# A change to a kernel

A Trainium2 kernel in raw Bass. Each change is traced through the code before it is run; then its result is given, and at the end why.

## The inputs

From the reference program:

~~~python
kernel_name = 'mk_flamingo_gated_d2_seqx_r8_b8f67b'
~~~

The reference program's inputs, by name, type and shape:

~~~text
x: float32 [4, 256, 256]
ctx_2048: float32 [4, 1601, 256]
g_xattn: float32 [2]
g_ffn: float32 [2]
L0_xattn_ln_w: float32 [256]
L0_xattn_ln_b: float32 [256]
L0_xattn_wq: float32 [2048, 256]
L0_xattn_wq_scale: float32 []
L0_xattn_q_in_scale: float32 [256]
L0_xattn_wqx: float32 [2048, 256]
L0_xattn_wqx_scale: float32 []
L0_xattn_qx_in_scale: float32 [256]
L0_xattn_wk: float32 [1024, 256]
L0_xattn_wk_scale: float32 []
L0_xattn_k_in_scale: float32 [256]
L0_xattn_wv: float32 [1024, 256]
L0_xattn_wv_scale: float32 []
L0_xattn_v_in_scale: float32 [256]
L0_xattn_w_kv_x: float32 [2048, 256]
L0_xattn_qln_w: float32 [128]
L0_xattn_qln_b: float32 [128]
L0_xattn_kln_w: float32 [128]
L0_xattn_kln_b: float32 [128]
L0_xattn_qxln_w: float32 [128]
L0_xattn_qxln_b: float32 [128]
L0_xattn_kxln_w: float32 [128]
L0_xattn_kxln_b: float32 [128]
L0_xattn_wproj: float32 [256, 4096]
L0_xattn_proj_w_scale: float32 []
L0_xattn_proj_in_scale: float32 []
L0_xattn_proj_smooth: float32 [4096]
L0_ffn_Wg: float32 [8, 256]
L0_ffn_W1: float32 [8, 128, 256]
L0_ffn_W2: float32 [8, 256, 128]
L0_ffn_W3: float32 [8, 128, 256]
L0_ffn_bias: float32 [8]
L1_xattn_Wq: float32 [256, 256]
L1_xattn_Wk: float32 [256, 256]
L1_xattn_Wv: float32 [256, 256]
L1_ffn_pweight: float32 [256, 256, 4]
L1_ffn_nweight: float32 [256, 256, 4]
L1_ffn_exps: float32 [4]
L1_ffn_bexps: float32 [4]
L1_ffn_mask_weight: float32 [4]
L1_ffn_scale: float32 [1]
L1_ffn_pbias: float32 [256, 4]
L1_ffn_nbias: float32 [256, 4]
L1_ffn_biasscale: float32 [1]
~~~

## The kernel

This version passes the check below. Parts that the changes do not touch are left out, as marked.

~~~python
import itertools
from contextlib import ExitStack
import concourse.bass as bass
from concourse import mybir
F32 = mybir.dt.float32
BF16 = mybir.dt.bfloat16
I16 = mybir.dt.int16
ALU = mybir.AluOpType
ACT = mybir.ActivationFunctionType
AX = mybir.AxisListType
P = 128
B, S, H = 4, 256, 256
SC = 1601
IC = H // P
NT = B * S // P
TB = S // P
D = 128
G = 8
HPG = 2
NQ = TB * HPG
KT = (SC + P - 1) // P
TAIL = SC - (KT - 1) * P
NGB = G * B
SELFC = KT * P
PCOLS = SELFC + S
KC = SC + S
KCOLS = KC + 2
KTILES = KT + TB
HALVES = ((0, 1024), (1024, PCOLS))
WCOLS = 2 * HPG * D + 4 * D
CQ, CQX, CK, CKX, CV, CVX = 0, 256, 512, 640, 768, 896
STAGE = 2 * IC * SC + 4 * IC * S
FF, NE = 128, 8
EH = NE // 2
NH1, D1 = 32, 8
HQ, R = NH1 // 4, 4 * D1
VC = D1 + 1
NBITS = 4
FP8_MAX = 448.0
EPS5, EPS6 = 1e-5, 1e-6
ROUND_F8 = 1.5 * 2.0 ** 20
LEAST_BITS, ROUND_BITS = 0x3C80, 0x0A40
ROUND_INT = 1.5 * 2.0 ** 23
NCH = 2 * G * HPG
WIDE = 8 * H
THREE = ((0, 0), (0, 1), (1, 0))
SQG = 4
SQC = (KC + P - 1) // P
SQW = P * SQC // SQG
RSC = KC + 15
BEFORE = 2 * STAGE + 2 * IC * WCOLS + 2 * SQG * SQW + 2 * SQW + 3 * 1024 + 2 * 2 * NQ * P + 2 * KCOLS + 2 * KTILES * D + 388
REST = (B - 1) * S
COLS = ["ln_w", "ln_b", "s_q", "s_qx", "s_k", "s_v"]
DCOLS = ["qln_w", "qln_b", "qxln_w", "qxln_b", "kxln_w", "kxln_b", "kln_w", "kln_b"]
SCAL = ["wq", "wqx", "wk", "wv", "pw", "pin", "gx0", "gx1", "gf0", "gf1", "scale", "bscale"]
KINDS = (("q", "wq", CQ, 256), ("qx", "wqx", CQX, 256), ("k", "wk", CK, 128), ("v", "wv", CV, 128))
QX, K, Q, V = (CQX, 256, 1), (CK, 128, 2), (CQ, 256, 0), (CV, 128, 3)
KX = (CKX, 128, None)
SEMS = """
x_in x_rest const_in w_in0 w_in1 ctx_in0 ctx_in1 ctx_in2 w_out wq_out ctx_out xq_out0 xq_out1
ident_zero ident_done mhalf_done w_sum w_cent gate_tanh consts_ready
ln_stats ln_aggr ln_eps ln_rs ln_out xw_turned xw_done
w_hi w_hi_pool w_lo_dve w_lo_pool ctx_hi ctx_lo_dve ctx_lo_pool
xq_scaled xq_step xq_added xq_done
ld_k ld_q ld_v ld_xq rs_row rs_in0 rs_in1
pa_full k_sq k_bias k_lo sums_out sums_in kr_pow v_hi v_lo st_done mv_done rs_pow nm_done normed
q_hi q_t32 q_lo pw_in pw_last pw_hi pw_lo acc_done
bank_full mm negmax exp_s sum_read p_pad p_hi p_lo s_hi s_lo
pt0_in0 pt0_in1 pt1_in0 pt1_in1 tv_done pv_free clipped y_exp y_mag y_add yq_done
wp_in0 wp_in1 wp_hi wp_lo proj_added
fw_tanh fw_coef fw_step
ffn_in ln2_turned ln2_hi ln2_lo ln2_x32 gate_full gate_exp rank_done route_step
# ... lines 73 to 79 stand in the diff
class Mem:
    pass
def w_view(t, c0):
    if c0 < CK:
        at, width, c = 2 * 2 * IC * D, 2 * HPG * D, c0
    elif c0 < CV:
        at, width, c = 0, 2 * D, c0 - CK
    else:
        at, width, c = 2 * 2 * IC * D + 2 * IC * 2 * HPG * D, 2 * D, c0 - CV
    return t[:, at:at + 2 * IC * width].rearrange("p (a i c) -> p a i c", a=2, i=IC)[:, :, :, c:]
def build(nc, A, out):
    m = Mem()
    whole = ExitStack()
    with whole:
        s = {n: whole.enter_context(nc.semaphore(n)) for n in SEMS}
        m.A, m.out = A, out
        m.w_split = nc.dram_tensor("w_split", (G, P, 2 * IC * WCOLS), BF16, kind="Internal").ap()
        m.context_d = nc.dram_tensor("context_d", (B, P, 2 * IC * SC), BF16, kind="Internal").ap()
        m.inputs_d = nc.dram_tensor("inputs_d", (B, P, 4 * IC * S), BF16, kind="Internal").ap()
        m.rs_d = nc.dram_tensor("rs_d", (2, P, SQC), F32, kind="Internal").ap()
        allocate(nc, m, whole)
        block = whole.enter_context(nc.Block())
        block.sync(lambda e: sp_program(e, m, s))
        block.gpsimd(lambda e: pool_program(e, m, s))
        block.vector(lambda e: dve_program(e, m, s))
        block.scalar(lambda e: act_program(e, m, s))
        block.tensor(lambda e: pe_program(e, m, s))
def allocate(nc, m, whole):
    def sb(ctx, name, shape, dt):
        return ctx.enter_context(nc.sbuf_tensor(name, shape, dt))
    def ps(name, shape, dt):
        return whole.enter_context(nc.psum_tensor(name, shape, dt))
    m.x = sb(whole, "x", [P, NT, H], F32)
    m.ident = sb(whole, "ident", [P, P], F32)
    m.mhalf = sb(whole, "mhalf", [P, 64], F32)
    m.cols = sb(whole, "cols", [P, len(COLS) * IC], F32)
    m.dcols = sb(whole, "dcols", [P, len(DCOLS)], F32)
    m.scal = sb(whole, "scal", [P, len(SCAL)], F32)
    m.gate = sb(whole, "gate", [P, 4], F32)
    m.rank = sb(whole, "rank", [P, NT, NE], F32)
    m.ones = sb(whole, "ones", [P, R], F32)
    m.wg = sb(whole, "wg", [P, IC, NE], F32)
    m.brow = sb(whole, "brow", [P, NE], F32)
    m.rsmc = sb(whole, "rsmc", [P, 2 * G * HPG], F32)
    m.st = sb(whole, "st", [P, NT, 6], F32)
    m.mv = sb(whole, "mv", [P, NT, 2], F32)
    m.rs = sb(whole, "rs", [P, NT], F32)
    m.l1_ffn_w = sb(whole, "l1_ffn_w", [P, 2, IC, H], BF16)
    m.l1_ffn_b = sb(whole, "l1_ffn_b", [P, H], F32)
    m.xr = sb(whole, "xr", [P, IC, REST], F32)
    m.ex = sb(whole, "ex", [P, IC, S], BF16)
    m.y32 = sb(whole, "y32", [P, IC, S], F32)
    m.xq = [sb(whole, f"xq{i}", [P, IC, S], BF16) for i in range(4)]
    m.score = ps("score", [P, 4 * 512], F32)
    m.tbs = ps("tb", [P, 2 * 512], F32)
    m.tb = [m.tbs[:, i * 512:(i + 1) * 512] for i in range(2)]
    m.pv = ps("pv", [P, 512], F32)
    m.pa = ps("pa", [P, 512], F32)
    with ExitStack() as attn:
        m.acc = sb(attn, "acc", [P, NT, H], F32)
        m.smc = sb(attn, "smc", [P, 2 * G * HPG], F32)
        m.wsum = [sb(attn, f"wsum{i}", [P, IC, 2], F32) for i in range(2)]
        m.rin = sb(attn, "rin", [P, 4 * IC], F32)
        m.win = sb(attn, "win", [P, 4 * IC], F32)
        with ExitStack() as c:
            sb(c, "free_start", [P, BEFORE], BF16)
            m.wf = [sb(c, "wf0", [P, IC, WCOLS], F32), None]
            sb(c, "free_keys", [P, 2 * 2 * NQ * P + 2 * KCOLS - 2 * IC * WCOLS], BF16)
            sb(c, "free_scores", [P, 2 * PCOLS], F32)
            m.cf = [sb(c, "cf0", [P, SC], F32), None]
            m.xn = sb(c, "xn", [P, NT, H], F32)
            sb(c, "free_values", [P, RSC + KTILES * D - SC - NT * H], F32)
            m.cf[1] = sb(c, "cf1", [P, SC], F32)
            sb(c, "free_prob", [P, PCOLS - SC], F32)
            sb(c, "free_prob1", [P, 2 * PCOLS], BF16)
            m.xw = sb(c, "xw", [P, IC, S], F32)
            sb(c, "free_turned", [P, IC, NT * P - S], F32)
            m.wf[1] = sb(c, "wf1", [P, IC, WCOLS], F32)
            m.wo = sb(c, "wo", [P, 2 * IC * WCOLS], BF16)
        with ExitStack() as c:
            m.stage = [sb(c, f"stage{i}", [P, STAGE], BF16) for i in range(2)]
            m.wsb = sb(c, "wsb", [P, 2 * IC * WCOLS], BF16)
            m.sq = sb(c, "sq", [P, SQG * SQW], F32)
            m.sqs = sb(c, "sqs", [P, SQW], F32)
            m.kn = [sb(c, f"kn{i}", [P, 512], F32) for i in range(2)]
            m.t32 = sb(c, "t32", [P, 512], F32)
            qt, kk, vv = [None, None], [None, None], [None, None]
            qt[0] = sb(c, "QT0", [P, 2, 2, NQ * P], BF16)
            kk[0] = sb(c, "KK0", [P, 2, KCOLS], BF16)
            vv[0] = sb(c, "VV0", [P, 2, KTILES, D], BF16)
            sb(c, "free_mid", [P, 194], F32)
            qt[1] = sb(c, "QT1", [P, 2, 2, NQ * P], BF16)
            kk[1] = sb(c, "KK1", [P, 2, KCOLS], BF16)
            m.S32 = [sb(c, f"S32_{i}", [P, PCOLS], F32) for i in range(2)]
            m.rsb = [m.x[:, :, :].rearrange("p t d -> p (t d)")[:, 0:RSC], sb(c, "rsb1", [P, RSC], F32)[:, :]]
            vv[1] = sb(c, "VV1", [P, 2, KTILES, D], BF16)
            m.QT, m.KK, m.VV = qt, kk, vv
            m.PB = [sb(c, f"PB{i}", [P, 2 * PCOLS], BF16) for i in range(2)]
            m.PT = [sb(c, f"PT{i}", [P, 2 * KTILES, 2 * P], BF16) for i in range(2)]
            m.catq = [sb(c, f"catq{i}", [P, 2 * NQ * P], BF16) for i in range(2)]
            m.wpr = sb(c, "wpr", [P, 2 * HPG * H], F32)
            m.wpb = sb(c, "wpb", [P, 2, 2 * HPG * H], BF16)
            m.ast = [sb(c, f"a_st{i}", [P, 4, 6], F32) for i in range(2)]
            m.amv = [sb(c, f"a_mv{i}", [P, 4, 2], F32) for i in range(2)]
            m.ars = [sb(c, f"a_rs{i}", [P, 4], F32) for i in range(2)]
            m.anm = [sb(c, f"a_nm{i}", [P, 4], F32) for i in range(2)]
            m.ssc = sb(c, "ssc", [P, SQC], F32)
            m.rr = sb(c, "rr", [P, SQC], F32)
            m.mxp = [sb(c, f"mxp{i}", [P, 1], F32) for i in range(2)]
            m.mx = [sb(c, f"mx{i}", [P, 2], F32) for i in range(2)]
            m.nmx = [sb(c, f"nmx{i}", [P, 2], F32) for i in range(2)]
            m.sums = [sb(c, f"sums{i}", [P, 2], F32) for i in range(2)]
            m.rsum = [sb(c, f"rsum{i}", [P, 2], F32) for i in range(2)]
            m.yq = [sb(c, f"yq{i}", [P, 512], BF16) for i in range(2)]
            m.ye = sb(c, "ye", [P, 512], BF16)
            m.ym = [sb(c, f"ym{i}", [P, 512], BF16) for i in range(2)]
            m.yt = sb(c, "yt", [P, 512], F32)
            m.rawh = sb(c, "rawh", [P, IC, 512], F32)[:, :, :]
        m.woh = flat(m.acc[:, NT // 2:, :]).bitcast(BF16)
        with ExitStack() as c:
            m.raw = [sb(c, f"raw{i}", [P, WIDE], F32) for i in range(2)]
            sb(c, "free_stage0", [P, STAGE - 4 * WIDE], BF16)
            m.w13 = sb(c, "w13", [P, 2, 2, IC, NE * FF], BF16)
            sb(c, "free_stage1", [P, STAGE - 4 * WIDE], BF16)
            m.w2 = sb(c, "w2", [P, 2, NE, H], BF16)
            m.f_xn = sb(c, "f_xn", [P, NT, H], F32)
            m.f_xT = sb(c, "f_xT", [P, 2, IC, NT * P], BF16)
            m.f_x32 = sb(c, "f_x32", [P, IC, NT * P], F32)
            m.route = {n: sb(c, "r_" + n, [P, NT, NE], F32) for n in (
                "ex", "sig", "s1", "eq", "key", "oh", "oh2", "ew")}
            m.route["rank"] = m.rank
            m.r_mx = sb(c, "r_mx", [P, NT], F32)
            m.f_th = [sb(c, f"f_th{i}", [P, 512], F32) for i in range(2)]
            m.f_g = [sb(c, f"f_g{i}", [P, 512], F32) for i in range(2)]
            sb(c, "free_small", [P, 3 * NE], F32)
            m.f_gT = [m.raw[0][:, :].bitcast(BF16)[:, i * 1024:(i + 1) * 1024].rearrange("p (a c) -> p a c", a=2)
                      for i in range(2)]
            m.w1 = sb(c, "l1_w", [P, 2, IC, 3 * H], BF16)
            stg = [sb(c, "l1_ctx0", [P, IC, 2, SC], BF16), None]
            qb = [sb(c, "QB0", [P, HQ, S], BF16), None]
            kt = [sb(c, "KT1_0", [P, HQ, KT * P], BF16), None]
            v1 = [sb(c, "V1_0", [P, KT, NH1, VC], F32), None]
            m.l1_xn = sb(c, "l1_xn", [P, TB, H], F32)
            m.l1_xT = sb(c, "l1_xT", [P, 2, IC, P], BF16)
            m.l1_st = sb(c, "l1_st", [P, TB, 6], F32)
# ... lines 225 to 230 stand in the diff
            m.l1_stack = [sb(c, f"l1_stack{i}", [P, NH1, 4, D1], BF16) for i in range(2)]
            m.praw = [sb(c, f"praw{i}", [P, WIDE], F32) for i in range(2)]
            m.b_pb = sb(c, "b_pb", [P, H, NBITS], F32)
            m.b_nb = sb(c, "b_nb", [P, H, NBITS], F32)
            m.b_bits = sb(c, "b_bits", [P, 3, NBITS], F32)
            m.b_w32 = sb(c, "b_w32", [P, IC, H], F32)
            m.b_coef = sb(c, "b_coef", [P, NBITS], F32)
            m.g_xn = sb(c, "g_xn", [P, TB, H], F32)
            m.g_xT = sb(c, "g_xT", [P, 2, IC, TB * P], BF16)
            m.OS = [sb(c, f"l1_O{i}", [P, S], F32) for i in range(2)]
            m.den = sb(c, "l1_den", [P, TB, 4], F32)
            m.att = sb(c, "l1_att", [P, TB, 4, D1], F32)
        with ExitStack() as c:
            stg[1] = sb(c, "l1_ctx1", [P, IC, 2, SC], BF16)
            qb[1] = sb(c, "QB1", [P, HQ, S], BF16)
            kt[1] = sb(c, "KT1_1", [P, HQ, KT * P], BF16)
            v1[1] = sb(c, "V1_1", [P, KT, NH1, VC], F32)
            m.P1 = [sb(c, f"P1_{i}", [P, 4 * S], F32) for i in range(4)]
        m.stg, m.QB, m.KT1, m.V1 = stg, qb, kt, v1
def col(m, n, ic):
    at = COLS.index(n) * IC + ic
    return m.cols[:, at:at + 1]
def dcol(m, n):
    return m.dcols[:, DCOLS.index(n):DCOLS.index(n) + 1]
def sc(m, n):
    return m.scal[:, SCAL.index(n):SCAL.index(n) + 1]
def flat(t):
    return t.rearrange("p a b -> p (a b)")
QUANT = (1, 2, 0, 3)
SCALES_AT = {11: (8,), 12: (9, 10), 13: (11,), 16: (12,), 17: (13,), 18: (14,), 19: (15,)}
STARTS_AT = {(11, "B"): 8, (12, "B"): 9, (13, "A"): 10, (13, "D"): 11, (16, "B"): 12, (17, "B"): 13, (18, "B"): 14, (19, "B"): 15}
ENDS_AT = {(12, "A"): 8, (12, "D"): 9, (13, "B"): 10, (14, "A"): 11, (17, "A"): 12, (18, "A"): 13, (19, "A"): 14, (20, "A"): 15}
ROUNDS_OUT = {13: (8, 9), 14: (10, 11), 18: (12,), 19: (13,), 20: (14,), 21: (15,)}
def raw_weights(m, g, c0, width):
    if g < 2:
        return m.wf[g][:, :, c0:c0 + width]
    return m.rawh[:, :, c0 % 512:c0 % 512 + width]
def split_weights(m, g, c0, width):
    if g == 0:
        return w_view(m.wsb, c0)[:, :, :, 0:width]
    if g == 1:
        return w_view(m.wo, c0)[:, :, :, 0:width]
    if c0 < CK:
        return m.woh.rearrange("p (a i c) -> p a i c", a=2, i=IC)[:, :, :, c0:c0 + width]
    at = (c0 - CK) // 256 * 1024
    return m.woh[:, at:at + 1024].rearrange("p (a i c) -> p a i c", a=2, i=IC)[:, :, :, c0 % 256:c0 % 256 + width]
def parts_of(g):
    return (QX, K, Q, V) if g < 2 else (V, KX, K, QX, Q)
def wait_weights(e, s, g, c0):
    if g < 2:
        e.wait_ge(s[f"w_in{g}"], 16)
    else:
        e.wait_ge(s[f"w_in{int(c0 < CK)}"], 16 * g)
def wait_split(e, s, g, keys):
    e.wait_ge(s["w_hi"], parts_before(g + 1) if not keys else parts_before(g) + 6)
    e.wait_ge(s["w_hi_pool"], plain_before(g + 1))
    e.wait_ge(s["w_lo_dve"], parts_before(g + 1) if not keys else parts_before(g) + 6)
    e.wait_ge(s["w_lo_pool"], plain_before(g + 1))
def parts_before(g):
    return 8 * min(g, 2) + 10 * max(g - 2, 0)
def plain_before(g):
    return 4 * min(g, 2) + 2 * max(g - 2, 0)
def wait_stored(e, s, g, keys):
    if g > 2:
        e.wait_ge(s["wq_out"], 16 * (g - 2))
    if not keys:
        e.wait_ge(s["w_out"], 32 * g)
PIECES = ((0, 0, SC), (1, 0, 801), (1, 801, SC))
def ctx_half(m, b, ic):
    o = 2 * ic * SC
    return m.stage[b % 2][:, o:o + 2 * SC].rearrange("p (a s) -> p a s", a=2)
def ctx_piece(m, b, i):
    ic, a, z = PIECES[i]
    if i == 0:
        raw = m.stage[b % 2][:, 2 * SC:4 * SC].bitcast(F32)
    elif i == 1:
        raw = m.rawh.rearrange("p i c -> p (i c)")[:, 0:z - a]
    elif b == 2:
        raw = flat(m.acc[:, NT // 2:, :])[:, 0:z - a]
    else:
# ... lines 311 to 317 left out
    at = 2 * IC * SC + QUANT[j % 4] * IC * S
# ... lines 319 to 371 left out
    at = QUANT[j % 4] * IC * S
# ... lines 373 to 390 left out
def pool_layernorm(e, m, s, k, eps, a=0, b=NT):
    e.wait_ge(s["ln_aggr"], k + 1)
    e.tensor_scalar(m.rs[:, a:b], m.mv[:, a:b, 1], eps, None, ALU.add).then_inc(s["ln_eps"], 1)
    e.wait_ge(s["ln_eps"], k + 1)
    e.tensor_tensor(m.rs[:, a:b], m.rs[:, a:b], m.mhalf[:, 0:b - a], ALU.pow).then_inc(s["ln_rs"], 1)
def pool_both_norms(e, m, s, k, a, b):
    e.wait_ge(s["ln_aggr"], k + 1)
    e.tensor_scalar(m.rs[:, a:b], m.mv[:, a:b, 1], 1.0 + EPS5, EPS5 * EPS5, ALU.mult, ALU.add).then_inc(s["ln_eps"], 1)
    e.wait_ge(s["ln_eps"], k + 1)
    e.tensor_tensor(m.rs[:, a:b], m.rs[:, a:b], m.mhalf[:, 0:b - a], ALU.pow).then_inc(s["ln_rs"], 1)
# ... lines 401 to 424 left out
def pool_prologue(e, m, s):
    e.memset(m.mhalf[:, :], -0.5).then_inc(s["mhalf_done"], 1)
# ... lines 427 to 431 left out
    for k in range(NE):
        i = e.memset(m.rank[:, :, k:k + 1], float(NE - k))
# ... lines 434 to 459 left out
def dve_sum_weights(e, m, s, g):
    keys = raw_weights(m, g, CK, 2 * D)
    wait_weights(e, s, g, CK)
    for ic in range(IC):
        i = e.tensor_reduce(m.wsum[g % 2][:, ic, :], keys[:, ic, :].rearrange("p (k d) -> p k d", k=2), AX.X, ALU.add)
    i.then_inc(s["w_sum"], 1)
def dve_centre_weights(e, m, s, g):
    e.wait_ge(s["w_sum"], g + 1)
    for ic in range(IC):
        keys = raw_weights(m, g, CK, 2 * D)[:, ic, :].rearrange("p (k d) -> p k d", k=2)
        i = e.scalar_tensor_tensor(keys, m.wsum[g % 2][:, ic, :].unsqueeze(2).broadcast_to([P, 2, D]), -1.0 / D, keys,
                                   ALU.mult, ALU.add)
# ... lines 472 to 487 left out
def dve_round_start(e, m, s, j):
    y, ex = quantised(m, j), m.ex[:, :, :].bitcast(I16)
# ... lines 490 to 494 left out
    e.tensor_scalar(ex, y.bitcast(I16), 0x7F80, None, ALU.bitwise_and).then_inc(s["xq_step"], 1)
    e.wait_ge(s["xq_step"], 3 * j + 2)
    e.tensor_scalar(ex, ex, LEAST_BITS, ROUND_BITS, ALU.max, ALU.add).then_inc(s["xq_step"], 1)
def dve_round_add(e, m, s, j):
    e.wait_ge(s["xq_step"], 3 * j + 3)
    e.tensor_tensor(m.y32[:, :, :], quantised(m, j), m.ex[:, :, :], ALU.add).then_inc(s["xq_added"], 1)
# ... lines 501 to 507 left out
def dve_norm_weighted(e, m, s, rest, ic):
    width = REST if rest else S
    at = TB * P * IC + ic * REST if rest else ic * S
    e.wait_ge(s["xw_turned"], IC * (rest + 1))
    e.tensor_scalar((m.xr if rest else m.xw)[:, ic, :], m.score[:, at:at + width], col(m, "ln_w", ic), col(m, "ln_b", ic),
                    ALU.mult, ALU.add).then_inc(s["xw_done"], 1)
# ... lines 514 to 520 left out
        at = COLS.index("s_" + kind) * IC
# ... lines 522 to 561 left out
        at = slice(k * D, (k + 1) * D)
# ... lines 563 to 569 left out
        at = slice(k * D, (k + 1) * D)
# ... lines 571 to 592 left out
    at = SCAL.index("gx0")
# ... lines 594 to 628 left out
CHUNKS = [(1, t, P) for t in range(KT - 1)] + [(1, KTILES - 1, TAIL)] + [(0, KT - 1 + t, P) for t in range(TB)]
# ... lines 630 to 644 left out
    at = ORDER.index(what)
# ... lines 646 to 664 left out
    at = SLOT[what] - 3
    if it >= NGB:
        it, at = it - 1, SLOT["PR"]
    elif at < 0:
        it, at = it - 1, at + len(SLOTS)
# ... lines 670 to 673 left out
    before = SLOTS[at][-1]
# ... lines 675 to 686 left out
def sp_attention(e, m, s):
# ... lines 688 to 706 left out
    def row_out(it):
# ... lines 708 to 712 left out
        e.dma_start(m.rs_d[it % 2], m.rr[:, :]).then_inc(s["rs_row"], 16)
# ... lines 714 to 787 left out
def pool_attention(e, m, s):
    def query_norm(it, i):
# ... lines 790 to 794 left out
        e.tensor_scalar(m.ars[i][:, :], m.amv[i][:, :, 1], EPS5, 1.0, ALU.add, ALU.mult).then_inc(s["rs_pow"], 1)
        e.wait_ge(s["rs_pow"], 2 * c + 1)
        e.tensor_tensor(m.ars[i][:, :], m.ars[i][:, :], m.mhalf[:, 0:4], ALU.pow).then_inc(s["rs_pow"], 1)
# ... lines 798 to 810 left out
    def key_norm(it):
# ... lines 812 to 816 left out
        e.tensor_tensor(m.rr[:, :], m.ssc[:, :], m.mhalf[:, 0:SQC], ALU.pow).then_inc(s["kr_pow"], 1)
# ... lines 818 to 836 left out
    def add_magnitudes(k):
# ... lines 838 to 842 left out
        e.tensor_tensor(m.yt[:, :], m.yq[k % 2][:, :], m.ym[k % 2][:, :], ALU.add).then_inc(s["y_add"], 1)
# ... lines 844 to 892 left out
    if (it, at) in ENDS_AT:
        dve_round_add(e, m, s, ENDS_AT[it, at])
        dve_round_end(e, m, s, ENDS_AT[it, at])
    if (it, at) in STARTS_AT:
        dve_round_start(e, m, s, STARTS_AT[it, at])
def dve_attention(e, m, s):
    def keys_low(it, i):
# ... lines 900 to 905 left out
        if i == 3:
            if it < 2:
                bias, hi, lo = m.dcols[:, 5:8:2], kk[:, 0, SC::KC - SC + 1], kk[:, 1, SC::KC - SC + 1]
                e.tensor_scalar(hi, bias, float(D) ** -0.5, None, ALU.mult).then_inc(s["k_bias"], 1)
                e.wait_ge(s["k_bias"], it + 1)
                e.scalar_tensor_tensor(lo, bias, float(D) ** -0.5, hi, ALU.mult, ALU.subtract)
# ... lines 912 to 946 left out
    def projected(i):
# ... lines 948 to 954 left out
        else:
            e.wait_ge(s["acc_done"], i)
            e.tensor_tensor(acc, bank[:, :], acc, ALU.add).then_inc(s["acc_done"], 1)
# ... lines 958 to 961 left out
        a, b, at, key = ((0, 1024, 0, 0), (1024, SC, 1024, 1024), (SELF0, SELF0 + S, SELFC, SC))[piece]
# ... lines 963 to 976 left out
    def offset(n):
# ... lines 978 to 983 left out
        for kind in range(2):
            c, top = m.score[:, BIAS[kind]:BIAS[kind] + 1], m.mx[par][:, kind:kind + 1]
            i = e.scalar_tensor_tensor(m.nmx[par][:, kind:kind + 1], top, c, c, ALU.add, ALU.subtract, reverse1=True)
# ... lines 987 to 1014 left out
    def exponents(k):
# ... lines 1016 to 1021 left out
        e.tensor_scalar(m.ye[:, :].bitcast(I16), y[:, :].bitcast(I16), 0x7F80, None,
                        ALU.bitwise_and).then_inc(s["y_exp"], 1)
        e.wait_ge(s["y_exp"], k + 1)
        e.tensor_scalar(m.ym[k % 2][:, :].bitcast(I16), m.ye[:, :].bitcast(I16), LEAST_BITS, ROUND_BITS, ALU.max,
                        ALU.add).then_inc(s["y_mag"], 1)
# ... lines 1027 to 1316 left out
def pe_attention(e, m, s):
# ... lines 1318 to 1447 left out
        for kind, a, b, at in parts:
# ... lines 1449 to 1452 left out
    def times_v(k, h):
# ... lines 1454 to 1463 left out
        for c in range(*HALF_CHUNKS[h]):
            kind, t, rows = CHUNKS[c]
            at = kind * 256
            first, last = (0, 12) if kind else (13, 14)
            for r, (v, a) in enumerate(((0, 0), (0, 1), (1, 0))):
                i = e.matmul(m.pv[:, at:at + 256], vv[0:rows, v, t, :], m.PT[k % 2][0:rows, turned(c, a), :],
# ... lines 1470 to 1544 left out
    at = slice(part * WIDE // 2, (part + 1) * WIDE // 2)
# ... lines 1546 to 1569 left out
def dve_add_projected(e, m, s, part):
# ... lines 1571 to 1574 left out
    e.scalar_tensor_tensor(flat(m.x[:, a:b, :]), flat(m.acc[:, a:b, :]), m.gate[:, 0:1], flat(m.x[:, a:b, :]), ALU.mult,
                           ALU.add).then_inc(s["proj_added"], 1)
# ... lines 1577 to 1617 left out
def dve_router(e, m, s, part, stage):
# ... lines 1619 to 1634 left out
    if stage == 0:
        e.wait_ge(s["ffn_in"], 32)
        e.wait_ge(s["gate_exp"], part + 1)
        then(e.tensor_scalar(t["ex"], t["ex"], 1.0, None, ALU.add))
        then(e.reciprocal(t["sig"], t["ex"]))
        then(e.tensor_tensor(t["s1"], t["sig"], m.brow[:, :].unsqueeze(1).broadcast_to([P, b - a, NE]), ALU.add))
    elif stage == 1:
        e.wait_ge(s["rank_done"], 1)
        find("oh")
        then(e.scalar_tensor_tensor(t["s1"], t["oh"], -1e30, t["s1"], ALU.mult, ALU.add))
    elif stage == 2:
        find("oh2")
    else:
        then(e.tensor_tensor(t["oh"], t["oh"], t["oh2"], ALU.add))
        then(e.tensor_tensor(t["oh"], t["oh"], t["sig"], ALU.mult))
        then(e.tensor_reduce(mx, t["oh"], AX.X, ALU.add))
# ... lines 1651 to 1701 left out
def dve_up(e, m, s, n):
# ... lines 1703 to 1706 left out
    e.scalar_tensor_tensor(th[:, :], th[:, :], 1.0, h1, ALU.add, ALU.mult).then_inc(s["f_mid"], 1)
# ... lines 1708 to 1720 left out
def dve_down(e, m, s, n):
# ... lines 1722 to 1725 left out
    e.scalar_tensor_tensor(m.x[:, t, :], m.pv[:, 0:H], m.gate[:, 2:3], m.x[:, t, :], ALU.mult,
                           ALU.add).then_inc(s["f_added"], 1)
def pool_feed_forward(e, m, s):
    e.memset(m.V1[0][:, :, :, D1:D1 + 1], 1.0).then_inc(s["l1_ones"], 1)
# ... lines 1730 to 1734 left out
def dve_feed_forward(e, m, s):
# ... lines 1736 to 1753 left out
    e.memset(m.pv[:, :], 0.0).then_inc(s["l1_pv0"], 1)
def act_feed_forward(e, m, s):
    for n in range(1, FFN_STEPS):
# ... lines 1757 to 1764 left out
        if n in (8, 9):
            i = n - 8
            e.wait_ge(s["praw_in"], 16 * (i + 1))
# ... lines 1768 to 1798 left out
        if first <= n < first + len(parts):
            out.append((parts[n - first], c))
        if n == first + len(parts) + 4:
            out.append(("stack", c))
    return out
def prepared(n):
    b, u = n // L1T, n % L1T
    out = [(what, b, c) for what, c in l1_slots(u + L1T)] if 0 < b < B else []
    if b + 1 < B:
        out += [(what, b + 1, c) for what, c in l1_slots(u)]
    for what, at, first in (("norm_start", 40, 0), ("norm_end", 45, 1)):
        if u == at and b + 2 < B:
            out.append((what, b + 2, 0))
        if n == first:
            out.append((what, 1, 0))
    return out
THREE_FROM = 12
def probabilities(m, n, half):
    i = n % 2 if n < THREE_FROM else (n - THREE_FROM) % 3
    return m.P1[2 * i + half] if i < 2 else m.praw[1][:, half * 4 * S:(half + 1) * 4 * S]
def score_bank(m, k):
    return m.tbs[:, :] if k % 3 == 2 else m.score[:, (k % 3) * 1024:(k % 3 + 1) * 1024]
def ffn_slots(n):
    order = sorted(range(L1C), key=lambda c: place(0, c))
    out = []
    if n == 5:
        out.append(("norm_start", 0))
    if n == 6:
        out.append(("norm_end", 0))
    if EARLY_KEYS - 1 <= n < EARLY_KEYS - 1 + TB:
        out.append(("turn_x", n - EARLY_KEYS + 1))
    if n < L1C:
        out += [(what, order[n]) for what in PARTS]
    if 2 <= n < 2 + L1C:
        out.append(("stack", order[n - 2]))
    return out
FFN_STEPS = L1C + 3
EARLY_KEYS = 8
def place(b, c):
    if b == 0:
        return EARLY_KEYS + c if c < TB else c - TB if c - TB < EARLY_KEYS else c
    return L1C * b + c
def l1_rows(c):
    return TAIL if c == L1C - 1 else P
def x_bank(m, b):
    return m.pa if b else m.tb[1]
def sp_layer1(e, m, s):
    e.wait_ge(s["acc_done"], NGB)
    e.dma_start(m.praw[0][:, :], m.A["pweight"].rearrange("p a b c -> p (a b c)")).then_inc(s["praw_in"], 16)
    e.wait_ge(s["praw_in"], 16)
    e.dma_start(m.praw[1][:, :], m.A["nweight"].rearrange("p a b c -> p (a b c)")).then_inc(s["praw_in"], 16)
    e.dma_start(flat(m.b_pb[:, :, :]), m.A["pbias"].partition_broadcast(P)).then_inc(s["const_in"], 16)
    e.dma_start(flat(m.b_nb[:, :, :]), m.A["nbias"].partition_broadcast(P)).then_inc(s["const_in"], 16)
    e.dma_start(flat(m.b_bits[:, :, :]), m.A["bits"].partition_broadcast(P)).then_inc(s["const_in"], 16)
    for k in range(L1C):
        sp_turn_stack(e, m, s, 0, next(c for c in range(L1C) if place(0, c) == k))
    e.wait_ge(s["f_added"], NT)
    load_l1_context(e, m, s, 1)
    e.wait_ge(s["l1_pa"], L1C)
    load_l1_context(e, m, s, 2)
    for b in range(1, B):
        for c in range(L1C):
            sp_turn_stack(e, m, s, b, c)
        if b + 2 < B:
            e.wait_ge(s["l1_pa"], L1C * (b + 1))
            load_l1_context(e, m, s, b + 2)
    for b in range(B):
        sp_last(e, m, s, b)
    e.wait_ge(s["out_done"], 16 * NT)
def stacks_turned(k):
    return k // 2 + 1
def sp_turn_stack(e, m, s, b, c):
    p, k = b % 2, place(b, c)
    e.wait_ge(s["stack_up"], k + 1)
    if b >= 2 and c == 0:
        e.wait_ge(s["l1_s"], 2 * L1T * (b - 1))
    out = m.QB[p][:, :, c * P:(c + 1) * P] if c < TB else m.KT1[p][:, :, (c - TB) * P:(c - TB + 1) * P]
    e.dma_start_transpose(out, m.l1_stack[k % 2][:, :, :, :].rearrange("p h s d -> p (h s d)")).then_inc(
        s[f"stack_in{k % 2}"], 16)
def sp_last(e, m, s, b):
# ... lines 1879 to 1884 stand in the diff
        e.tensor_scalar(m.l1_rs[:, :], m.l1_mv[:, :, 1], EPS5, None, ALU.add).then_inc(s["xrs_eps"], 1)
        e.wait_ge(s["xrs_eps"], b + 1)
# ... lines 1887 to 1897 stand in the diff
    for n in range(B * L1T):
        b, u = n // L1T, n % L1T
        for what, made, c in prepared(n):
            pool_prepare(e, m, s, made, what, c)
        for done in range(B - 1):
            if b == B - 1 and u == last_turns(done)[0]:
                pool_last(e, m, s, done)
    pool_last(e, m, s, B - 1)
def dve_prepare(e, m, s, b, what, c):
    p, k, rows = b % 2, place(b, c), l1_rows(c)
    kn = m.l1_kn[k % 3]
    heads = kn[0:rows, :].rearrange("p (h d) -> p h d", d=D1)
    if what == "norm_start":
        e.wait_ge(s["f_added"], TB * (b + 1))
        for t in range(TB):
            i = e.bn_stats(m.l1_st[:, t, :], m.x[:, TB * b + t, :])
        i.then_inc(s["xst_done"], 1)
        e.wait_ge(s["xst_done"], b + 1)
        for t in range(TB):
            i = e.bn_aggr(m.l1_mv[:, t, :], m.l1_st[:, t, :])
        i.then_inc(s["xmv_done"], 1)
    elif what == "norm_end":
        e.wait_ge(s["xrs_done"], b + 1)
        e.wait_ge(s["xmv_done"], b + 1)
        if b:
            e.wait_ge(s["xt_full"], TB * b)
        for t in range(TB):
            i = e.tensor_scalar(m.l1_xn[:, t, :], m.x[:, TB * b + t, :], m.l1_mv[:, t, 0:1], m.l1_rs[:, t:t + 1],
                                ALU.subtract, ALU.mult)
        i.then_inc(s["xn_done"], 1)
    elif what == "turn_x":
        e.wait_ge(s["xT_hi"], TB * b + c + 1)
        e.tensor_tensor(m.l1_xT[:, 1, :, :].rearrange("p i t -> p (i t)"), x_bank(m, b)[:, 0:IC * P],
                        m.l1_xT[:, 0, :, :].rearrange("p i t -> p (i t)"), ALU.subtract).then_inc(s["xT_lo"], 1)
    elif what == "product":
        if b:
            product_out(e, m, s, b, c)
        e.wait_ge(s["l1_kn"], k + 1)
        e.tensor_tensor(m.l1_sq[0:rows, :], kn[0:rows, :], kn[0:rows, :], ALU.mult).then_inc(s["l1_sq"], 1)
        e.wait_ge(s["l1_sq"], k + 1)
        if k >= 3:
            e.wait_ge(s["l1_rr0"], k - 2)
        e.tensor_reduce(m.l1_ss[k % 3][0:rows, :], m.l1_sq[0:rows, :].rearrange("p (h d) -> p h d", d=D1),
                        AX.X, ALU.add).then_inc(s["l1_ss"], 1)
    elif what == "stack":
        st = m.l1_stack[k % 2]
        twice = heads.unsqueeze(2).broadcast_to([rows, NH1, 2, D1])
        if c >= TB:
            part = [st[0:rows, :, 0:2, :], st[0:rows, :, 2:4, :]]
        else:
            part = [st[0:rows, :, 0::2, :], st[0:rows, :, 1::2, :]]
        e.wait_ge(s["l1_rr"], k + 1)
        e.tensor_tensor(heads, heads, m.l1_rr[k % 3][0:rows, :].unsqueeze(2).broadcast_to([rows, NH1, D1]),
                        ALU.mult).then_inc(s["l1_hd"], 1)
        e.wait_ge(s["l1_hd"], k + 1)
        if k >= 2:
            e.wait_ge(s[f"stack_in{k % 2}"], 16 * stacks_turned(k - 2))
        e.tensor_copy(part[0], twice).then_inc(s["l1_s0"], 1)
        e.wait_ge(s["l1_s0"], k + 1)
        e.tensor_tensor(part[1], twice, part[0], ALU.subtract).then_inc(s["stack_up"], 1)
def dve_ffn_weights(e, m, s, k):
    bits, coef, raw, pb, bias = m.b_bits, m.b_coef, m.praw[0], m.b_pb, m.l1_ffn_b
    top = float(2 ** NBITS - 1)
    if k == 0:
        e.wait_ge(s["fw_coef"], 1)
        e.tensor_scalar(coef[:, :], coef[:, :], 1.0, None, ALU.add).then_inc(s["fw_step"], 1)
        e.wait_ge(s["fw_step"], 1)
        e.reciprocal(coef[:, :], coef[:, :]).then_inc(s["fw_step"], 1)
        e.wait_ge(s["fw_step"], 2)
        e.tensor_tensor(coef[:, :], coef[:, :], bits[:, 0, :], ALU.mult).then_inc(s["fw_step"], 1)
        e.wait_ge(s["fw_step"], 3)
        e.tensor_scalar(coef[:, :], coef[:, :], sc(m, "scale"), 0.5, ALU.mult, ALU.mult).then_inc(s["fw_step"], 1)
    elif k == 1:
        e.wait_ge(s["fw_tanh"], 2)
        e.tensor_tensor(raw[:, :], raw[:, :], m.praw[1][:, :], ALU.subtract).then_inc(s["fw_step"], 1)
    elif k == 2:
        soft = raw[:, :].rearrange("p (w n) -> p w n", n=NBITS)
        e.wait_ge(s["fw_step"], 5)
        e.tensor_tensor(soft, soft, coef[:, :].unsqueeze(1).broadcast_to([P, IC * H, NBITS]),
                        ALU.mult).then_inc(s["fw_step"], 1)
    elif k == 3:
        e.wait_ge(s["fw_step"], 6)
        e.tensor_reduce(flat(m.b_w32[:, :, :]), raw[:, :].rearrange("p (w n) -> p w n", n=NBITS), AX.X,
                        ALU.add).then_inc(s["fw_step"], 1)
# ... lines 1982 to 1993 left out
    elif k == 7:
        e.wait_ge(s["fw_step"], 10)
        e.tensor_reduce(bias[:, :], pb[:, :, :], AX.X, ALU.add).then_inc(s["fw_step"], 1)
    elif k == 8:
# ... lines 1998 to 2000 left out
        e.tensor_scalar(bias[:, :], bias[:, :], top, ROUND_INT, ALU.mult, ALU.add).then_inc(s["fw_step"], 1)
# ... lines 2002 to 2011 left out
def dve_last(e, m, s, b, what):
# ... lines 2013 to 2030 left out
    else:
# ... lines 2032 to 2034 left out
        e.scalar_tensor_tensor(m.x[:, n, :], product_bank(m, b, t), m.gate[:, 3:4], m.x[:, n, :], ALU.mult,
                               ALU.add).then_inc(s["last_mul"], 1)
        e.wait_ge(s["last_mul"], n + 1)
        e.tensor_tensor(m.x[:, n, :], m.x[:, n, :], m.l1_ffn_b[:, :], ALU.add).then_inc(s["last_add"], 1)
# ... lines 2039 to 2056 left out
def dve_layer1(e, m, s):
# ... lines 2058 to 2063 left out
    def third(b, hq):
# ... lines 2065 to 2068 left out
        e.reciprocal(m.den[:, :, :], v[:, :, :, D1]).then_inc(s["l1_den"], 1)
        e.wait_ge(s["l1_den"], h + 1)
        e.tensor_tensor(m.att[:, :, :, :], v[:, :, :, 0:D1],
                        m.den[:, :, :].unsqueeze(3).broadcast_to([P, TB, 4, D1]), ALU.mult).then_inc(s["l1_att"], 1)
        e.wait_ge(s["l1_att"], h + 1)
        e.scalar_tensor_tensor(xs, m.att[:, :, :, :].rearrange("p t h d -> p t (h d)"), m.gate[:, 1:2], xs, ALU.mult,
                               ALU.add).then_inc(s["l1_added"], 1)
# ... lines 2076 to 2092 left out
def product_out(e, m, s, b, c):
    copy = e.copy if b == 0 else e.tensor_copy
    k, rows = place(b, c), l1_rows(c)
    e.wait_ge(s["l1_pa"], k + 1)
    if k >= 3:
        e.wait_ge(s["stack_up"], k - 2)
    copy(m.l1_kn[k % 3][0:rows, :], m.pa[0:rows, 0:H]).then_inc(s["l1_kn"], 1)
    if c >= TB:
# ... lines 2101 to 2104 left out
        copy(m.V1[b % 2][0:rows, c - TB, :, 0:D1], m.pa[0:rows, H:2 * H].rearrange(
            "p (h d) -> p h d", d=D1)).then_inc(s["l1_v"], 1)
def act_prepare(e, m, s, b, what, c):
    if what == "turn_x":
        q = TB * b + c
        e.wait_ge(s["xt_full"], q + 1)
        if q:
            e.wait_ge(s["l1_pa"], place((q - 1) // TB, (q - 1) % TB) + 1)
# ... lines 2113 to 2115 left out
def act_layer1(e, m, s):
    def exponentials(b, u, half):
# ... lines 2118 to 2127 left out
        if u % L1U < L1U - 1:
            e.activation(pr[:, :], bank, ACT.Exp, scale=float(D1) ** -0.5).then_inc(s["l1_exp"], 1)
        else:
            e.activation(pr[0:TAIL, :].rearrange("p (h t) -> p h t", h=2)[:, :, 0:S],
                         bank[0:TAIL, :].rearrange("p (h t) -> p h t", h=2)[:, :, 0:S], ACT.Exp,
                         scale=float(D1) ** -0.5).then_inc(s["l1_exp"], 1)
# ... lines 2134 to 2138 left out
def pe_prepare(e, m, s, b, what, c):
    p, k, rows = b % 2, place(b, c), l1_rows(c)
    if what == "turn_x":
        e.wait_ge(s["xn_done"], b + 1)
        if c and b:
            e.wait_ge(s["l1_kn"], place(b, c - 1) + 1)
# ... lines 2145 to 2148 left out
        elif b == 1:
            e.wait_ge(s["l1_v"], KT)
# ... lines 2151 to 2156 left out
    elif what in PARTS:
        if what == "begin":
# ... lines 2159 to 2161 left out
            elif b == 0 and c == 0:
                e.wait_ge(s["l1_v"], EARLY_KEYS)
            elif b == 0 and c > TB and k != EARLY_KEYS + TB:
                e.wait_ge(s["l1_v"], c - TB)
            elif b and c >= TB:
                if c % 2:
                    e.wait_ge(s["l1_v"], KT * b + c - TB)
                else:
                    e.wait_ge(s["l1_att"], HQ * (b - 1) + c // 2)
            elif not b:
                e.wait_ge(s["l1_kn"], k)
# ... lines 2173 to 2181 left out
        for n_ in steps:
# ... lines 2183 to 2185 left out
            else:
                t = c - TB
                i = e.matmul(m.pa[0:rows, :], m.stg[p][:, ic, a, t * P:t * P + rows], m.w1[:, w, ic, H:3 * H],
                             start=(n_ == 0), stop=(n_ == 5))
        if what == "product":
            i.then_inc(s["l1_pa"], 1)
def pe_layer1(e, m, s):
    def scores(b, u, half):
# ... lines 2194 to 2208 left out
        for tt in range(2):
            t = 2 * (u % L1U) + tt
            if t < KT:
                rows = P if t < KT - 1 else TAIL
                for j in (2 * half, 2 * half + 1):
                    at = (j % 2) * 512 + tt * S
                    r = e.matmul(bank[0:rows, at:at + S], m.KT1[p][j * R:(j + 1) * R, hq, t * P:t * P + rows],
                                 m.QB[p][j * R:(j + 1) * R, hq, :], start=True, stop=True)
        r.then_inc(s["l1_s"], 1)
    def times_v(b, u, tt):
# ... lines 2219 to 2222 left out
        rows = P if t < KT - 1 else TAIL
        if tt == 0:
            e.wait_ge(s["l1_exp"], 2 * n + 2)
        if u < L1U:
            e.wait_ge(s["l1_v"], KT * b + t + 1)
        if t == 0:
            h = HQ * b + hq
            e.wait_ge(s["l1_os"], h) if h else e.wait_ge(s["l1_pv0"], 1)
        for j in range(4):
            at = (2 * (j % 2) + tt) * S
            r = e.matmul(m.pv[j * R:j * R + VC, 0:S], m.V1[p][0:rows, t, 4 * hq + j, :],
                         probabilities(m, n, j // 2)[0:rows, at:at + S], start=(t == 0), stop=(t == KT - 1),
# ... lines 2235 to 2237 left out
    def third(b, hq):
# ... lines 2239 to 2244 left out
        elif hq == HQ - 1:
            e.wait_ge(s["l1_v"], KT * (b + 2))
        elif hq == 0:
            e.wait_ge(s["l1_kn"], place(b + 1, 1) + 1)
        else:
            e.wait_ge(s["l1_v"], KT * (b + 1) + 2 * hq + 2 - TB)
# ... lines 2251 to 2351 left out
~~~

## The check

Each version is built for the chip and then run in the instruction-level simulator with its race detector on. The run must end, and the outputs must be finite and agree with the reference within bounds. A version can fail by a data race, a semaphore race, a deadlock, NaN or inf, wrong values, a read of memory that it has not written, or a refusal by the build. The simulator fills memory that was never written with NaN and refuses most reads of bytes that still belong to an earlier tile.

## Change 1, to the kernel above

~~~diff
--- before.py
+++ after.py
@@ -73,7 +73,7 @@
 up_full f_tanh f_mid f_act f_gate f_turned g_hi g_lo down_full f_added
 l1w_hi l1w_lo l1_ones
 xst_done xmv_done xrs_eps xrs_done xn_done xt_full xT_hi xT_lo
-l1_pa l1_kn l1_sq l1_ss l1_rr0 l1_rr l1_pv0 praw_in   l1_v l1_hd l1_s0 stack_up
+l1_pa l1_kn l1_sq l1_ss l1_rr0 l1_rr l1_newton l1_pv0 praw_in   l1_v l1_hd l1_s0 stack_up
 stack_in0 stack_in1 l1_s l1_exp l1_pv l1_os l1_ot l1_den l1_att l1_added
 last_turned last_hi last_lo last_full last_mul last_add out_done
 """.split()
@@ -225,6 +225,8 @@
             m.l1_mv = sb(c, "l1_mv", [P, TB, 2], F32)
             m.l1_rs = sb(c, "l1_rs", [P, TB], F32)
             m.l1_sq = sb(c, "l1_sq", [P, H], F32)
+            m.l1_nx = sb(c, "l1_nx", [P, NH1], F32)
+            m.l1_na = sb(c, "l1_na", [P, NH1], F32)
             m.l1_ss = [sb(c, f"l1_ss{i}", [P, NH1], F32) for i in range(3)]
             m.l1_rr = [sb(c, f"l1_rr{i}", [P, NH1], F32) for i in range(3)]
             m.l1_kn = [sb(c, f"l1_kn{i}", [P, H], F32) for i in range(3)]
@@ -1879,6 +1881,29 @@
     for t in range(TB * b, TB * (b + 1)):
         e.wait_ge(s["last_add"], t + 1)
         e.dma_start(m.out[t * P:(t + 1) * P, :], m.x[:, t, :]).then_inc(s["out_done"], 16)
+GUESS = float(0x5F37)
+NEWTON = 3
+NORM_STEPS = 1 + 4 * NEWTON
+def pool_inverse_root(e, m, s, k, rows):
+    x, y, a = m.l1_nx[0:rows, :], m.l1_rr[k % 3][0:rows, :], m.l1_na[0:rows, :]
+    at = (NORM_STEPS - 1) * k
+    def high(t):
+        return t.bitcast(I16).rearrange("p (h w) -> p h w", w=2)[:, :, 1]
+    e.wait_ge(s["l1_rr"], k)
+    e.tensor_scalar(x, m.l1_ss[k % 3][0:rows, :], 1.0 / D1, EPS6, ALU.mult, ALU.add).then_inc(s["l1_rr0"], 1)
+    e.wait_ge(s["l1_rr0"], k + 1)
+    if k >= 3:
+        e.wait_ge(s["l1_hd"], k - 2)
+    e.tensor_scalar(high(y), high(x), -0.5, GUESS, ALU.mult, ALU.add).then_inc(s["l1_newton"], 1)
+    for i in range(NEWTON):
+        e.wait_ge(s["l1_newton"], at + 4 * i + 1)
+        e.tensor_tensor(a, y, y, ALU.mult).then_inc(s["l1_newton"], 1)
+        e.wait_ge(s["l1_newton"], at + 4 * i + 2)
+        e.tensor_tensor(a, a, x, ALU.mult).then_inc(s["l1_newton"], 1)
+        e.wait_ge(s["l1_newton"], at + 4 * i + 3)
+        e.tensor_scalar(a, a, -0.5, 1.5, ALU.mult, ALU.add).then_inc(s["l1_newton"], 1)
+        e.wait_ge(s["l1_newton"], at + 4 * i + 4)
+        e.tensor_tensor(y, y, a, ALU.mult).then_inc(s["l1_rr" if i == NEWTON - 1 else "l1_newton"], 1)
 def pool_prepare(e, m, s, b, what, c):
     if what == "norm_start":
         e.wait_ge(s["xmv_done"], b + 1)
@@ -1887,11 +1912,8 @@
         e.tensor_tensor(m.l1_rs[:, :], m.l1_rs[:, :], m.mhalf[:, 0:TB], ALU.pow).then_inc(s["xrs_done"], 1)
     elif what == "product":
         k, rows = place(b, c), l1_rows(c)
-        ss, rr = m.l1_ss[k % 3][0:rows, :], m.l1_rr[k % 3][0:rows, :]
         e.wait_ge(s["l1_ss"], k + 1)
-        e.tensor_scalar(rr, ss, 1.0 / D1, EPS6, ALU.mult, ALU.add).then_inc(s["l1_rr0"], 1)
-        e.wait_ge(s["l1_rr0"], k + 1)
-        e.tensor_tensor(rr, rr, m.mhalf[0:rows, 0:NH1], ALU.pow).then_inc(s["l1_rr"], 1)
+        pool_inverse_root(e, m, s, k, rows)
 def pool_layer1(e, m, s):
     e.wait_ge(s["f_added"], NT)
     e.memset(m.V1[1][:, :, :, D1:D1 + 1], 1.0).then_inc(s["l1_ones"], 1)
~~~

### Trace

1. The diff, hunk by hunk.
- Hunk 1: adds the semaphore `l1_newton` to `SEMS`.
- Hunk 2: adds SBUF tensors `l1_nx` and `l1_na`, each [128, 32] fp32, ahead of `l1_ss`. Everything after them in that scope moves up by 256 bytes per partition.
- Hunk 3: adds `pool_inverse_root` on GpSimd, with a bit-trick seed and three Newton trips. It touches `l1_nx`, `l1_na`, `l1_rr[k % 3]`, `l1_ss[k % 3]` and the semaphores `l1_rr`, `l1_rr0`, `l1_hd`, `l1_newton`.
- Hunk 4: in `pool_prepare`, removes the two instructions that wrote `rr` (the `tensor_scalar` and the `pow`) and calls the new function. The wait on `l1_ss` stays, and the wait on `l1_rr0` moves into the function.

2. Counts on `l1_newton`. `NORM_STEPS` = 13 and `at` = 12k. One call increments once for the seed, four times each for i = 0 and 1, and three times for i = 2, whose last instruction goes to `l1_rr`. The total is 1 + 4 + 4 + 3 = 12, which agrees with `at`.
- k = 0: the seed brings 1. Waits 1, 2, 3, 4 at i = 0, then 5 to 8, then 9 to 12. Each value is set by the instruction directly before the wait.
- k = 1: the seed brings 13 = `at + 1`.
- k = 7: `at` = 84, waits 85 to 96.
- The last k follows the same formula. `L1C` is defined in lines left out. With k in the tens the count stays in the hundreds.

Only GpSimd increments this semaphore, one instruction at a time, so every wait is met by exactly one increment.

3. Can the new waits block for ever? `e.wait_ge(s["l1_rr"], k)` is met by the last instruction of call k − 1 on the same engine. This needs k to rise in program order, which the old `wait_ge(s["l1_rr0"], k + 1)` also needed.

`wait_ge(s["l1_hd"], k - 2)` needs the VectorE "stack" step of k − 3. GpSimd has already passed `l1_ss >= k + 1`, which follows `wait_ge(s["l1_kn"], k + 1)` in the "product" step. `product_out` increments `l1_kn` only after `wait_ge(s["stack_up"], k - 2)`, and `stack_up` comes after `l1_hd` in the same "stack" step. The new wait is therefore already satisfied when it is reached, and no cycle forms.

4. Reuse of the single buffers `l1_nx` and `l1_na`. Can call k overwrite `x` while call k − 1 still reads it? The last read of `x` is `tensor_tensor(a, a, x)` at i = 2, and the last read of `a` is the final `tensor_tensor(y, y, a)`, which increments `l1_rr`. The wait `l1_rr >= k` stands before the first write of `x` in call k, and the chain of waits places the first write of `a` later still. Inside a call, `a = y*y` at trip i + 1 waits on the increment of the `y = y*a` that last read `a`. Both buffers are ordered.

5. `l1_ss` and `l1_rr` across engines. VectorE rewrites `l1_ss[k % 3]` after `l1_rr0 >= k - 2`. `l1_rr0` is still incremented by the one instruction that reads `l1_ss`, so that wait keeps its meaning. VectorE reads `l1_rr[k % 3]` after `l1_rr >= k + 1`, which the final write of `y` sets. The write into `y` at k ≥ 3 follows `l1_hd >= k - 2`, the completion of the VectorE read of that slot for k − 3.

6. First writes under the new names. `x` is written whole over `0:rows` by the first `tensor_scalar` before `high(x)` reads it, ordered by `l1_rr0 >= k + 1`. `a` is written whole by `a = y*y` before any read of it. Neither is read early.

7. Who writes `y` before its first read? In the old code `tensor_scalar(rr, ss, ...)` wrote all 4 bytes of each element. That line is gone, and its result now goes to `x`. The first write of `y` is `tensor_scalar(high(y), high(x), -0.5, GUESS, ...)`.

`high(t)` views the [rows, 32] fp32 tile as [rows, 32, 2] int16 and takes index 1. Per partition it writes bytes 2–3, 6–7, …, 126–127 of the 128-byte row, so 64 bytes are written and bytes 0–1, 4–5, …, 124–125 are not. The next instruction, `tensor_tensor(a, y, y, ALU.mult)`, reads all 128 bytes as fp32.

At k = 0, 1, 2 the slots `l1_rr0`, `l1_rr1`, `l1_rr2` are used for the first time. No printed line writes them earlier. The diff adds no memset, and the shown start of `pool_feed_forward` sets only `V1[0]`. The other printed use of `l1_rr` is the VectorE read in "stack".

8. What do those low halves hold at k = 0? `l1_rr` is allocated in the feed-forward scope, which lies over the attention scopes. Ahead of it stand `raw` and `free_stage0` (21000 bytes), `w13` and `free_stage1` (21000), `w2` 8192, `f_xn` 8192, `f_xT` 8192, `f_x32` 8192, the routing tiles and `f_th`/`f_g` (about 10000), `w1` 6144, `l1_ctx0` 12808, `QB0` 4096, `KT1_0` 26624 and `V1_0` 14976. That is about 150000 bytes into the scope.

The attention scope is longer than this: `BEFORE` alone is about 74000 bytes, followed by `QT1`, `KK1`, `S32`, `rsb1`, `VV1` (about 41000), `PB` (about 15000) and `PT` (30720). The bytes therefore either still belong to an attention tile or were never written. In both cases the read of the low halves at k = 0 is a read of memory not written under the name `l1_rr0`, and the check lists that as a failure.

9. Would the values be wrong apart from that? The seed sets sign, exponent and seven mantissa bits. For x = 1.0 the high half is 0x3F80 = 16256, and −8128 + 24375 = 16247 = 0x3F77, about 0.965. Stale low bits move the seed by under 1%. Three trips take an error of about 4% to 0.3%, then 1e-5, then fp32 rounding. A NaN fill in the low half does not make the word NaN, since the exponent is overwritten. NaN and wrong values do not follow.

10. Legality and space. All new operands are in SBUF, as GpSimd requires. `high` starts 2 bytes into a word, which meets the element-size alignment for int16 in the Trainium skill, "SBUF — State Buffer". Whether GpSimd accepts a strided int16 `tensor_scalar` with float immediates, the Trainium skill does not say. One semaphore is added against the 256 on the core, of which some are reserved. The 256 bytes of growth shift the later tiles, including the `praw` pair, whose loads wait on `acc_done`. The full total is not formed here.

11. Weighing. The counts, waits and cross-engine orders close in steps 2 to 6, and the numerics hold in step 9. The read of the unwritten low halves of `l1_rr0` by `a = y*y` at k = 0 occurs on every schedule and comes first among the faults found. A build refusal of the int16 instruction is possible but unsupported by any printed line. The forecast is a refused read of bytes that `l1_rr0` has not yet written.

Verdict before the run: it reads memory that it has not written, or goes out of bounds (chance of passing: 22 in 100).

### Result

The version read memory that it had not written, or went out of bounds.

~~~text
RuntimeError: Attempt to read data for sbuf tensor l1_rr0 (id: 142) accessed memory that's potentially conflicting with
  - PT0 (line 109, 
~~~

## Trying a fix

Steps 7 and 8 found this: `l1_rr0` in the message is `y` at k = 0, and its unwritten low halves still belong to PT0; the message is cut after "line 109". `l1_rr1` and `l1_rr2` share the slip. A whole, ordered write of each slot before its seed is needed.

~~~diff
--- before.py
+++ after.py
@@ -1887,5 +1887,5 @@
 def pool_inverse_root(e, m, s, k, rows):
     x, y, a = m.l1_nx[0:rows, :], m.l1_rr[k % 3][0:rows, :], m.l1_na[0:rows, :]
-    at = (NORM_STEPS - 1) * k
+    at = (NORM_STEPS - 1) * k + min(k + 1, 3)
     def high(t):
         return t.bitcast(I16).rearrange("p (h w) -> p h w", w=2)[:, :, 1]
@@ -1895,4 +1895,7 @@
     if k >= 3:
         e.wait_ge(s["l1_hd"], k - 2)
+    else:
+        e.memset(y, 0.0).then_inc(s["l1_newton"], 1)
+        e.wait_ge(s["l1_newton"], at)
     e.tensor_scalar(high(y), high(x), -0.5, GUESS, ALU.mult, ALU.add).then_inc(s["l1_newton"], 1)
     for i in range(NEWTON):
~~~

The first three calls cover 128 rows each, so the memsets claim all of every `l1_rr` slot, at the point where `y` was written anyway. The three extra increments bring the base to 1, 14, 27, then 39 at k = 3, matching the new `at`. The tail call comes later with fewer rows. No space is added. What remains is a hidden fault, such as the int16 arithmetic or an order in lines left out; that risk is small. Chance of passing: 85 in 100.

The patched version passed the check.

The pass confirms that a whole write of each `l1_rr` slot before its seed ends the refusal; the patched version was not run on a chip. It cures the fault and keeps the int16 seed and the Newton trips, at the price of a `memset` and a wait in three calls. "The first three calls cover 128 rows each" guesses at the left-out `L1C`; the printed `place` gives c = 2, 3 and 4.

## Why change 1 failed

The deciding rule is the check's own: most reads of bytes that still belong to an earlier tile are refused. Before the change, `tensor_scalar(rr, ss, 1.0 / D1, EPS6, ...)` wrote whole words of the slot first; the change sent that result to `x`.

By the arithmetic only the checker objects: stale low bits move the seed by under 2^-7 relative, and three Newton trips remove that.

The trace in hindsight. Step 7 decided it. Four figures in step 8 are false, and none changes the forecast. The first is "`raw` and `free_stage0` (21000 bytes)". `STAGE` = 6404 + 2048 = 8452 and `WIDE` = 2048, so `raw` takes 16384 bytes and `free_stage0` 260 bf16 elements, 520 bytes: 16904. The same holds for `w13` with `free_stage1`. The second is the 74000 for `BEFORE`: its terms add up to 38866 bf16, 77732 bytes. The third is the sum, "about 150000 bytes into the scope": the tiles named there add up to about 141500. The fourth is the 41000 for `QT1` to `VV1`, which take 42060 bytes.

Step 8 left the owner open; the message settles it as `PT0`. The build accepted the int16 instruction, which closes the doubt of step 10, and the space fitted. Steps 2 and 3 rested on left-out lines for `L1C` and the order of k; the patched version keeps the waits of step 3, and its count on `l1_newton` starts higher by `min(k + 1, 3)`. No second fault showed.

To carry over. When a change replaces a whole-element first write with a write through a narrower `bitcast` view, count the bytes written against the bytes that the next instruction reads. The same holds for a first write that leaves out rows or columns. In a scope laid over earlier tiles, the first use of each slot reads whatever the partial write left.
